# A change to a kernel

A Trainium2 kernel in raw Bass. Each change is traced through the code before it is run; then its result is given, and at the end why.

## The kernel

This version passes the check below. Parts that the changes do not touch are left out, as marked.

~~~python
from contextlib import ExitStack
import concourse.bass as bass
from concourse import mybir
# ... lines 4 to 9 stand in the diff
P = 128
LN_EPS = 1e-5
RMS_EPS = 1e-5
QUANT_FLOOR = 1e-5
QMAX = 127.0
MASKED_SCORE = 1e-9
MAGIC = 12582912.0
def xattn_bitffn_kernel(nc, x, ctx_in, mask, wq, bq, wk, bk, wv, bv, wo, bo, w1, b1, w2, b2, out):
    NB, S, D = x.shape
    S2 = ctx_in.shape[1]
    F = w1.shape[0]
    HD = 32
    HG = P // HD
    G = D // P
    T = S // P
    KD = D // P
    KF = F // P
    U = G * T
    CH = 512
    FC = F // CH
# ... lines 30 to 32 left out
    with ExitStack() as stack:
        def sb(name, shape, dt=F32):
            return stack.enter_context(nc.sbuf_tensor(name, shape, dt))
# ... lines 36 to 39 left out
        ident = sb("ident", [P, P])
        ident_b = sb("ident_b", [P, P], BF16)
        ones = sb("ones", [P, P])
        neg_half = sb("neg_half", [P, T])
# ... lines 44 to 79 stand in the diff
        bn1 = sb("bn1", [P, T, 6])
        mv1 = sb("mv1", [P, T, 2])
# ... lines 82 to 85 left out
        ln2 = sb("ln2", [P, 5, T])
        y = sb("y", [P, T, D])
# ... lines 88 to 105 stand in the diff
            wo_full x2_ready ln2_part ln2_stats ln2_math
            y_ready y_abs y_scales y_magic qx_ready x2b2_ready
            f_full f_evac gelu_done sq_done h_abs h_rms h_scales h_magic qh_ready""".split()
# ... lines 109 to 115 stand in the diff
                   f_full=8 * T, f_evac=8 * T, gelu_done=T, sq_done=T, h_abs=T, h_rms=2 * T, h_scales=4 * T,
                   h_magic=T, qh_ready=T)
        credit = dict(f_evac=2, qh_ready=2, out0=16, out1=16)
        def wait(eng, name, batch, k):
            v = batch * per[name] + (k + credit.get(name, 0))
            if not isinstance(v, int) or v > 0:
                eng.wait_ge(s[name], v)
# ... lines 123 to 128 left out
        QO = [("q", 0), ("q", 1), ("q", 2), ("o", 0), ("q", 3), ("o", 1), ("o", 2), ("o", 3)]
        FU = []
        for t in range(T + 1):
            if t < T:
                FU += [("xT", t, 0)] + [("z", t, c) for c in range(FC)]
# ... lines 134 to 198 stand in the diff
                return ps_f[n % 2]
            def ffn_xT(b, t):
                wait(pe, "qx_ready", b, t + 1)
                bank = f_bank(b, ("xT", t, 0))[:].bitcast(BF16)
                for k in range(KD):
                    last = nc.tensor.transpose(bank[:, k * P:(k + 1) * P], q_x[:, t, k * P:(k + 1) * P], ident_b[:])
                last.then_inc(s["f_full"], 1)
            def ffn_up(b, t):
                wait(pe, "f_evac", b, FU.index(("xT", t, 0)) + 1)
# ... lines 208 to 214 stand in the diff
                wait(pe, "qh_ready", b, t + 1)
                for j in range(2):
# ... lines 217 to 230 stand in the diff
                if piece == 1:
                    ffn_xT(b, t)
                elif piece == 2:
                    ffn_up(b, t)
                    if t > 0:
# ... lines 236 to 254 stand in the diff
                    last.then_inc(s["pt_full"], 1)
            def before_units(a, first):
                wait(pe, "ctx_loaded", a, 16)
                wait(pe, "x2_ready", a - 1, 3)
                for k in range(KD):
                    last = nc.tensor.transpose(ps_s[0][:, k * S2:(k + 1) * S2], ctx_s[:, k * P:(k + 1) * P],
# ... lines 261 to 267 stand in the diff
                if first:
                    pe.wait_ge(s["wk_in"], 16)
                    pe.wait_ge(s["wv_in"], 16)
                for g in range(G):
                    for k in range(KD):
                        last = nc.tensor.matmul(ps_s[1][:, g * S2:(g + 1) * S2], wk_s[:, k, g * P:(g + 1) * P],
                                                ctxT[:, k], start=(k == 0), stop=(k == KD - 1))
                last.then_inc(s["kv_full"], 1)
                for k in range(KD):
                    last = nc.tensor.matmul(ps_s[0][0:S2, :], ctxT[:, k], wv_s[:, k], start=(k == 0),
                                            stop=(k == KD - 1))
                last.then_inc(s["kv_full"], 1)
            def scores(a, u):
                g, t = divmod(u, T)
                if u == 0:
                    wait(pe, "kv_evac", a, 3)
                elif u >= 2:
                    wait(pe, "exp_done", a, u - 1)
                if t == 0:
                    wait(pe, "qo_evac", a, QO.index(("q", g)) + 1)
                nc.tensor.matmul(ps_s[u % 2][:, 0:GK], qT[:, g, t * P:(t + 1) * P], kblk[:, g],
                                 start=True, stop=True).then_inc(s["sc_full"], 1)
            def transpose_probs(a, u):
# ... lines 291 to 296 stand in the diff
                last.then_inc(s["pt_full"], 1)
# ... lines 298 to 303 stand in the diff
                    last = nc.tensor.matmul(ps_a[n % 2][i * HD:(i + 1) * HD, :], v_s[:, h * HD:(h + 1) * HD],
                                            probT[0:S2, g % 2, i], start=True, stop=True)
# ... lines 306 to 322 stand in the diff
                if attention:
                    before_units(a, first)
                for u in range(U):
                    g, t = divmod(u, T)
                    if attention:
# ... lines 328 to 333 stand in the diff
                        if u >= 2:
# ... lines 335 to 340 stand in the diff
                    if more:
                        transpose_xn(a + 1, (0, 1))
                    attend(a, G - 1)
                    if more:
                        transpose_xn(a + 1, (2, 3))
                    project_out(a, (0, 1), first)
                if ffn:
                    ffn_hT(b, T - 1)
                    ffn_down(b, T - 1)
                if attention:
# ... lines 351 to 370 stand in the diff
                step(b)
            step(NB - 2, more=False)
            step(NB - 1, attention=False)
        @block.scalar
        def _(act):
# ... lines 376 to 382 stand in the diff
                                   ps_t[n % 2][0:S2, :].rearrange("p (h q) -> p h q", h=HG)
                                   ).then_inc(s["pt_evac"], 1)
            def evac_qo(a, what, g):
                n = QO.index((what, g))
                wait(act, "qo_full", a, n + 1)
                if what == "q":
# ... lines 389 to 395 stand in the diff
                    last = nc.scalar.activation(prob[:, u % 3, i * S2:(i + 1) * S2],
                                                ps_s[u % 2][:, i * S2:(i + 1) * S2], ACT.Exp,
                                                bias=nmax[:, u % 4, i:i + 1], accum_out=psums[:, u % 4, i:i + 1])
                last.then_inc(s["exp_done"], 1)
            def gelu(b, t):
# ... lines 401 to 409 stand in the diff
                for u in range(U):
                    g, t = divmod(u, T)
                    if attention:
# ... lines 413 to 418 stand in the diff
                        if u >= 2:
# ... lines 420 to 425 stand in the diff
                    if more:
                        evac_pt(a + 1, 0)
                        evac_pt(a + 1, 1)
                    evac_qo(a, "o", G - 1)
# ... lines 430 to 440 stand in the diff
            step(NB - 1, attention=False)
# ... lines 442 to 475 stand in the diff
                v.bn_stats(out=bn1[:, t], in_=xn[:, t]).then_inc(s["ln1_part"], 1)
                wait_apart(dve, "ln1_part", a, t + 1)
                v.bn_aggr(out=mv1[:, t], in_=bn1[:, t]).then_inc(s["ln1_stats"], 1)
            def ln1_apply(a, t):
                wait(dve, "ln1_rstd", a, 1)
                v.tensor_scalar(xn[:, t], xn[:, t], mv1[:, t, 0:1], rstd1[:, t:t + 1], ALU.subtract, ALU.mult
# ... lines 482 to 488 stand in the diff
                              ).then_inc(s["kv_evac"], 1)
                wait(dve, "kv_full", a, 2)
                for i in range(HG):
                    r = slice(i * HD, (i + 1) * HD)
                    last = v.tensor_tensor(kblk[r, :, i], ps_s[1][r, 0:G * S2].rearrange("p (g c) -> p g c", g=G),
# ... lines 494 to 500 stand in the diff
                if u == 0:
                    wait(dve, "hidden_ready", a, 1)
                wait_apart(dve, "sc_full", a, u + 1)
                v.copy_predicated(sc, hidden_key[:, t].unsqueeze(1).to_broadcast([P, HG, S2]),
                                  masked_c[:].unsqueeze(2).to_broadcast([P, HG, S2])).then_inc(s["sc_masked"], 1)
                wait(dve, "sc_masked", a, u + 1)
                v.tensor_reduce(out=nmax[:, u % 4], in_=sc, op=ALU.max, axis=AX_X, negate=True
                                ).then_inc(s["sc_max"], 1)
# ... lines 509 to 521 stand in the diff
                v.bn_aggr(out=mv2[:, t], in_=bn2[:, t]).then_inc(s["ln2_stats"], 1)
            def quantize_x(b):
                wait(dve, "ln2_math", b, 2)
                wait(dve, "out0", b, 0)
                wait(dve, "out1", b, 0)
# ... lines 527 to 529 left out
                for t in range(T):
                    wait(dve, "y_ready", b, t + 1)
                    v.tensor_reduce(out=yq[:, 0, t:t + 1], in_=y[:, t], op=ALU.max, axis=AX_X,
                                    apply_absolute_value=True).then_inc(s["y_abs"], 1)
                wait(dve, "y_abs", b, T)
                wait(dve, "ln2_math", b, 6)
                v.tensor_tensor(yq[:, 1], yq[:, 0], ln2[:, 4], ALU.mult).then_inc(s["y_scales"], 1)
                wait(dve, "y_scales", b, 1)
                v.tensor_scalar(yq[:, 1], yq[:, 1], QUANT_FLOOR, None, ALU.max).then_inc(s["y_scales"], 1)
                wait(dve, "y_scales", b, 2)
                v.reciprocal(yq[:, 2], yq[:, 1]).then_inc(s["y_scales"], 1)
                v.tensor_scalar(y_deq[:], yq[:, 1], w_deq[:, 0:1], None, ALU.mult).then_inc(s["y_scales"], 1)
                wait(dve, "y_scales", b, 4)
                v.tensor_tensor(yq[:, 3], yq[:, 2], ln2[:, 4], ALU.mult).then_inc(s["y_scales"], 1)
                wait(dve, "y_scales", b, 5)
                v.tensor_scalar(yq[:, 3], yq[:, 3], QMAX, None, ALU.mult).then_inc(s["y_scales"], 1)
# ... lines 546 to 549 left out
            def f_bank(b, use):
                n = FU.index(use)
                wait(dve, "f_full", b, n + 1)
# ... lines 553 to 559 stand in the diff
                for c in range(FC):
                    bank = f_bank(b, ("z", t, c))
# ... lines 562 to 564 left out
            def quantize_h(b, t):
                wait(dve, "gelu_done", b, t + 1)
                v.tensor_reduce(out=hs[:, 3, t:t + 1], in_=hid[:, t % 2], op=ALU.max, axis=AX_X,
                                apply_absolute_value=True).then_inc(s["h_abs"], 1)
# ... lines 569 to 573 left out
                v.reciprocal(hs[:, 5, t:t + 1], hs[:, 4, t:t + 1]).then_inc(s["h_scales"], 1)
# ... lines 575 to 581 left out
                v.tensor_scalar(hid[:, t % 2], hid[:, t % 2], hs[:, 6, t:t + 1], MAGIC, ALU.mult, ALU.add
                                ).then_inc(s["h_magic"], 1)
# ... lines 584 to 590 stand in the diff
                if t == 0:
                    wait(dve, "x2b2_ready", b, 1)
                v.scalar_tensor_tensor(y[:, t], bank[:], h_deq[:, t:t + 1], y[:, t], ALU.mult, ALU.add
                                       ).then_inc(s["f_evac"], 1)
            def ffn_piece(b, u):
                t, piece = divmod(u, 4)
# ... lines 597 to 600 left out
                elif piece == 2:
                    evac_up(b, t)
                    if t > 0:
# ... lines 604 to 610 stand in the diff
                    evac_kv(a)
                if ffn:
                    quantize_x(b)
                for u in range(U):
                    if attention:
                        softmax_max(a, u)
                        if u >= 1:
                            softmax_inv(a, u - 1)
                        if next_ln and 8 <= u < 12:
                            ln1_stats(a + 1, u - 8)
                        if next_ln and 12 <= u < 16:
# ... lines 622 to 640 stand in the diff
            v.memset(pinv[:], 0.0).then_inc(s["out1"], credit["out1"])
            v.memset(kblk[:], 0.0).then_inc(s["kblk_zero"], 1)
            for t in range(T):
# ... lines 644 to 656 stand in the diff
            step(NB - 1, attention=False)
        @block.gpsimd
        def _(pool):
            gp = nc.gpsimd
            def ln1_math(a):
                wait_apart(pool, "ln1_stats", a, T)
                gp.tensor_scalar(veps1[:], mv1[:, :, 1], LN_EPS, 1.0, ALU.add, ALU.mult).then_inc(s["ln1_veps"], 1)
                wait(pool, "ln1_veps", a, 1)
# ... lines 665 to 671 stand in the diff
                gp.tensor_scalar(ln2[:, 0], mv2[:, :, 1], LN_EPS, 1.0, ALU.add, ALU.mult).then_inc(s["ln2_math"], 1)
                wait(pool, "ln2_math", b, 1)
                gp.tensor_tensor(ln2[:, 1], ln2[:, 0], neg_half[:], ALU.pow).then_inc(s["ln2_math"], 1)
                wait(pool, "ln2_math", b, 2)
                gp.tensor_tensor(ln2[:, 2], mv2[:, :, 1], ln2[:, 1], ALU.mult).then_inc(s["ln2_math"], 1)
                wait(pool, "ln2_math", b, 3)
                gp.tensor_tensor(ln2[:, 3], ln2[:, 2], ln2[:, 1], ALU.mult).then_inc(s["ln2_math"], 1)
                wait_apart(pool, "ln2_math", b, 4)
                gp.tensor_scalar(ln2[:, 3], ln2[:, 3], RMS_EPS, 1.0, ALU.add, ALU.mult).then_inc(s["ln2_math"], 1)
                wait(pool, "ln2_math", b, 5)
                gp.tensor_tensor(ln2[:, 4], ln2[:, 3], neg_half[:], ALU.pow).then_inc(s["ln2_math"], 1)
            def round_x(b):
# ... lines 684 to 687 left out
                gp.tensor_tensor(y[:], x2[:], b2_row[:].unsqueeze(1).to_broadcast([P, T, D]), ALU.add
                                 ).then_inc(s["x2b2_ready"], 1)
# ... lines 690 to 694 left out
            def rms_h(b, t):
# ... lines 696 to 699 left out
                gp.tensor_tensor(hs[:, 2, t:t + 1], hs[:, 1, t:t + 1], neg_half[:, 0:1], ALU.pow
# ... lines 701 to 719 stand in the diff
                        rms_h(b, u // 4 - 1)
                    if ffn and u % 4 == 1 and u > 1:
                        round_h(b, u // 4 - 1)
            gp.memset(ident[:], 0.0).then_inc(s["consts_pool"], 1)
# ... lines 724 to 726 left out
            pool.wait_ge(s["consts_pool"], 2)
# ... lines 728 to 738 stand in the diff
            step(NB - 2, next_ln=False)
            step(NB - 1, attention=False)
# ... lines 741 to 743 left out
def kernel(**inputs):
    import numpy as _np
# ... lines 746 to 752 stand in the diff
        arrays[f"in_{name}_dram"] = a
# ... lines 754 to 760 left out
~~~

## The check

Each version is built for the chip and then run in the instruction-level simulator with its race detector on. The run must end, and the outputs must be finite and agree with the reference within bounds. A version can fail by a data race, a semaphore race, a deadlock, NaN or inf, wrong values, a read of memory that it has not written, or a refusal by the build. The simulator fills memory that was never written with NaN and refuses most reads of bytes that still belong to an earlier tile. The race detector takes semaphore waits and drains, with what follows from them, as order. Queue order serves between TensorE's matmuls and transposes, except in the row-tile case below; on another engine it does not order a compute instruction's write after an earlier compute instruction's read, whatever the distance. It also counts as data races, when nothing orders them, two engines on one PSUM bank and 32-partition quadrant, reads included; two matmuls from different row tiles of one tiling mode into one bank and quadrant; and two Pool instructions in which different Q7 cores both read or both write the same 16 partitions, the cores being counted from each operand's start partition. A wait on an engine's compute instruction covers its earlier compute instructions. Most reads of SBUF or PSUM bytes last written under another tensor's name are refused, padding included.

## Change 1, to the kernel above

~~~diff
--- before.py
+++ after.py
@@ -4,6 +4,7 @@
 ALU = mybir.AluOpType
 ACT = mybir.ActivationFunctionType
 F32 = mybir.dt.float32
+F32R = mybir.dt.float32r
 BF16 = mybir.dt.bfloat16
 I32 = mybir.dt.int32
 AX_X = mybir.AxisListType.X
@@ -44,36 +45,37 @@
         masked_c = sb("masked_c", [P, 1])
         bq_col = sb("bq_col", [P, G])
         bk_col = sb("bk_col", [P, G])
-        bv_row = sb("bv_row", [P, D])
+        bv_col = sb("bv_col", [P, G])
         bo_row = sb("bo_row", [P, D])
         b1_row = sb("b1_row", [P, F])
         b2_row = sb("b2_row", [P, D])
-        wq_s = sb("wq_s", [P, KD, D])
+        wq_h = sb("wq_h", [P, KD, D], F32R)
+        wq_l = sb("wq_l", [P, KD, D], F32R)
+        wo_h = sb("wo_h", [P, KD, D], F32R)
+        wo_l = sb("wo_l", [P, KD, D], F32R)
         wk_s = sb("wk_s", [P, KD, D])
         wv_s = sb("wv_s", [P, KD, D])
-        wo_s = sb("wo_s", [P, KD, D])
         w1T = sb("w1T", [P, KD, F], BF16)
         w2T = sb("w2T", [P, KF, D], BF16)
         w_abs = sb("w_abs", [P, 2, 4])
         w_mean = sb("w_mean", [P, 2])
         w_inv = sb("w_inv", [P, 2])
         w_deq = sb("w_deq", [P, 2])
-        stage = sb("stage", [P, KD * F])
-        hid = stage[:, 0:2 * F].rearrange("p (r f) -> p r f", r=2)
-        probT = stage[:, 2 * F:4 * F].rearrange("p (r h s) -> p r h s", r=2, h=HG)
-        x_res = sb("x_res", [P, T, D])
+        hid = sb("hid", [P, 2, F])
+        probT = sb("probT", [P, 2, HG, S])
         x2 = sb("x2", [P, T, D])
         xn = sb("xn", [P, T, D])
-        xnT = sb("xnT", [P, KD, S])
+        xnT_h = sb("xnT_h", [P, KD, S], F32R)
+        xnT_l = sb("xnT_l", [P, KD, S], F32R)
         ctx_s = sb("ctx_s", [S2, D])
-        ctxT = sb("ctxT", [P, KD, S2])
         kblk = sb("kblk", [P, G, HG, S2])
         v_s = sb("v_s", [S2, D])
-        mask_s = sb("mask_s", [P, T, S2], I32)
         hidden_key = sb("hidden_key", [P, T, S2], I32)
         qT = sb("qT", [P, G, S])
         prob = sb("prob", [P, 3, GK])
-        oT = qT
+        ctxT = prob[:, 2].rearrange("p (k c) -> p k c", k=KD)
+        oT_h = sb("oT_h", [P, G, S], F32R)
+        oT_l = sb("oT_l", [P, G, S], F32R)
         nmax = sb("nmax", [P, 4, HG])
         psums = sb("psums", [P, 4, HG])
         pinv = sb("pinv", [P, 4, HG])
@@ -88,18 +90,18 @@
         yq = sb("yq", [P, 4, T])
         y_deq = sb("y_deq", [P, T])
         q_x = sb("q_x", [P, T, D], BF16)
-        q_xT = sb("q_xT", [P, 2, KD, P], BF16)
+        q_xT = sb("q_xT", [P, KD, P], BF16)
         hs = sb("hs", [P, 7, T])
         h_deq = sb("h_deq", [P, T])
-        q_h = sb("q_h", [P, 2, F], BF16)
-        q_hT = sb("q_hT", [P, 2, KF, P], BF16)
+        q_h = sb("q_h", [P, F], BF16)
+        q_hT = sb("q_hT", [P, KF, P], BF16)
         ps_s = [psum(f"ps_s{i}", [P, CH]) for i in range(2)]
         ps_t = [psum(f"ps_t{i}", [P, CH]) for i in range(2)]
         ps_a = [psum(f"ps_a{i}", [P, CH]) for i in range(2)]
         ps_f = [psum(f"ps_f{i}", [P, CH]) for i in range(2)]
-        names = """wq_in wk_in wv_in wo_in w1_in w2_in bias_in bias_col_in x_loaded res_loaded ctx_loaded mask_loaded out0 out1
+        names = """wq_in wk_in wv_in wo_in piece0_in piece1_in wq_high wq_split wo_high wo_split bias_in bias_col_in x_loaded res_loaded ctx_loaded mask_loaded out0 out1
             consts_pool consts_dve waits_over bias_ready
-            w_abs_done w_sum_full w_scaled w_clipped w_magic wT_full wT_evac w_stats kblk_zero
+            w_abs_done w_sum_full w_clipped w_magic wT_full wT_evac w_stats kblk_zero xT_low oT_low
             ln1_part ln1_stats ln1_veps ln1_rstd xn_ready xres_ready hidden_ready
             kv_full kv_evac pt_full pt_evac qo_full qo_evac
             sc_full sc_masked sc_max exp_done inv_ready prob_ready
@@ -109,7 +111,7 @@
         s = {n: sem(n) for n in names}
         per = dict(x_loaded=16, res_loaded=16, ctx_loaded=16, mask_loaded=16, out0=32, out1=32,
                    ln1_part=T, ln1_stats=T, ln1_veps=1, ln1_rstd=1, xn_ready=T, xres_ready=1, hidden_ready=1,
-                   kv_full=3, kv_evac=3, pt_full=KD + U, pt_evac=KD + U, qo_full=2 * G, qo_evac=2 * G,
+                   kv_full=3, kv_evac=3, pt_full=KD + U, pt_evac=KD + U, qo_full=2 * G, qo_evac=2 * G, xT_low=KD, oT_low=G,
                    sc_full=U, sc_masked=U, sc_max=U, exp_done=U, inv_ready=U, prob_ready=U,
                    wo_full=T, x2_ready=T, ln2_part=T, ln2_stats=T, ln2_math=6,
                    y_ready=T, y_abs=T, y_scales=6, y_magic=T, qx_ready=T, x2b2_ready=1,
@@ -134,65 +136,102 @@
             if t > 0:
                 FU += [("hT", t - 1, 0), ("hT", t - 1, 1), ("y", t - 1, 0)]
         x_v = x.rearrange("b (t p) d -> b p t d", p=P)
+        w1_v = w1.rearrange("(j c p) d -> j p c d", p=P, c=KF // 4)
+        w2_v = w2.rearrange("(j p) f -> j p f", p=P)
+        WP = 4
         mask_v = mask.rearrange("b o (t p) k -> (b o) p t k", p=P)
         out_v = out.rearrange("b (t p) d -> b t p d", p=P)
         block = stack.enter_context(nc.Block())
         @block.sync
         def _(sp):
             sp.dma_start(xn[:], x_v[0]).then_inc(s["x_loaded"], 16)
-            sp.dma_start(x_res[:], x_v[0]).then_inc(s["res_loaded"], 16)
             sp.dma_start(ctx_s[:], ctx_in[0]).then_inc(s["ctx_loaded"], 16)
-            sp.dma_start(mask_s[:], mask_v[0]).then_inc(s["mask_loaded"], 16)
-            for name, w, dst in (("wk_in", wk, wk_s), ("wv_in", wv, wv_s), ("wq_in", wq, wq_s)):
+            sp.dma_start(y[:], wq.rearrange("(k p) n -> p k n", p=P)).then_inc(s["wq_in"], 16)
+            for v, dst in ((bq, bq_col), (bk, bk_col), (bv, bv_col)):
+                sp.dma_start(dst[:], v.rearrange("(g p) -> p g", p=P), allow_slow_non_contiguous=True
+                             ).then_inc(s["bias_col_in"], 16)
+            for name, w, dst in (("wk_in", wk, wk_s), ("wv_in", wv, wv_s)):
                 sp.dma_start(dst[:], w.rearrange("(k p) n -> p k n", p=P)).then_inc(s[name], 16)
-            sp.dma_start(stage[:].rearrange("p (c d) -> p c d", c=KF),
-                         w1.rearrange("(c p) d -> p c d", p=P)).then_inc(s["w1_in"], 16)
-            for v, dst in ((bv, bv_row), (bo, bo_row), (b1, b1_row), (b2, b2_row)):
+            sp.dma_start(hidden_key[:], mask_v[0]).then_inc(s["mask_loaded"], 16)
+            def load_piece(n):
+                if 2 <= n < 2 * WP + 2:
+                    sp.wait_ge(s["w_abs_done"], n - 1)
+                elif n >= 2:
+                    sp.wait_ge(s["wT_full"], 4 * (n - 2 * WP - 1))
+                m, j = divmod(n % (2 * WP), WP)
+                if m == 0:
+                    dst, src = hid[:, n % 2].rearrange("p (c d) -> p c d", d=D), w1_v[j]
+                else:
+                    dst, src = hid[:, n % 2], w2_v[j]
+                sp.dma_start(dst, src).then_inc(s[f"piece{n % 2}_in"], 16)
+            load_piece(0)
+            load_piece(1)
+            sp.wait_ge(s["wq_split"], 1)
+            sp.dma_start(y[:], wo.rearrange("(k p) n -> p k n", p=P)).then_inc(s["wo_in"], 16)
+            for v, dst in ((bo, bo_row), (b1, b1_row), (b2, b2_row)):
                 sp.dma_start(dst[:], v.rearrange("(a d) -> a d", a=1).to_broadcast([P, v.shape[0]])
                              ).then_inc(s["bias_in"], 16)
-            sp.dma_start(wo_s[:], wo.rearrange("(k p) n -> p k n", p=P)).then_inc(s["wo_in"], 16)
-            sp.wait_ge(s["wT_full"], KD * FC)
-            sp.dma_start(stage[:].rearrange("p (c f) -> p c f", c=KD),
-                         w2.rearrange("(c p) f -> p c f", p=P)).then_inc(s["w2_in"], 16)
+            sp.dma_start(x2[:], x_v[0]).then_inc(s["res_loaded"], 16)
             def prefetch(a):
                 wait(sp, "kv_full", a, 1)
                 sp.dma_start(ctx_s[:], ctx_in[bass.ds(a + 1, 1)].rearrange("a k d -> (a k) d")
                              ).then_inc(s["ctx_loaded"], 16)
-                wait(sp, "hidden_ready", a, 1)
-                sp.dma_start(mask_s[:], mask_v[bass.ds(a + 1, 1)].rearrange("a p t k -> (a p) t k")
-                             ).then_inc(s["mask_loaded"], 16)
                 wait(sp, "pt_full", a, KD)
                 sp.dma_start(xn[:], x_v[bass.ds(a + 1, 1)].rearrange("a p t d -> (a p) t d")
                              ).then_inc(s["x_loaded"], 16)
+            def prefetch_mask(a):
+                wait(sp, "sc_masked", a, U)
+                sp.dma_start(hidden_key[:], mask_v[bass.ds(a + 1, 1)].rearrange("a p t k -> (a p) t k")
+                             ).then_inc(s["mask_loaded"], 16)
             def prefetch_residual(a):
-                wait(sp, "x2_ready", a, T)
-                sp.dma_start(x_res[:], x_v[bass.ds(a + 1, 1)].rearrange("a p t d -> (a p) t d")
+                wait(sp, "x2b2_ready", a, 1)
+                sp.dma_start(x2[:], x_v[bass.ds(a + 1, 1)].rearrange("a p t d -> (a p) t d")
                              ).then_inc(s["res_loaded"], 16)
             def store(b):
                 for t in range(T):
                     wait(sp, "f_evac", b, FU.index(("y", t, 0)) + 1)
                     sp.dma_start(out_v[bass.ds(b, 1), t].rearrange("a p d -> (a p) d"), y[:, t]
                                  ).then_inc(s[f"out{t % 2}"], 16)
+            for n in range(2, 2 * WP):
+                load_piece(n)
             prefetch(0)
-            prefetch_residual(0)
+            for n in range(2 * WP, 4 * WP):
+                load_piece(n)
+            prefetch_mask(0)
             with sp.Fori(0, NB - 2) as b:
+                prefetch_residual(b)
                 prefetch(b + 1)
                 store(b)
-                prefetch_residual(b + 1)
+                prefetch_mask(b + 1)
+            prefetch_residual(NB - 2)
             store(NB - 2)
             store(NB - 1)
             wait(sp, "out0", NB - 1, per["out0"])
             wait(sp, "out1", NB - 1, per["out1"])
         @block.tensor
         def _(pe):
-            def transpose_weights(base, blocks):
-                for n, ins in enumerate(blocks):
-                    n += base
-                    if n >= 2:
-                        pe.wait_ge(s["wT_evac"], n - 1)
-                    for j, w in enumerate(ins):
-                        last = nc.tensor.transpose(ps_f[n % 2][:, j * P:(j + 1) * P], w, ident[:])
+            def sum_weights():
+                pe.wait_ge(s["w_abs_done"], 2 * WP)
+                nc.tensor.matmul(ps_f[0][:, 0:2 * WP], ones[:], w_abs[:].rearrange("p m j -> p (m j)"),
+                                 start=True, stop=True).then_inc(s["w_sum_full"], 1)
+            def transpose_piece(n):
+                m, j = divmod(n, WP)
+                pe.wait_ge(s["w_magic"], n + 1)
+                for q in range(4):
+                    i = 4 * n + q
+                    if i >= 2:
+                        pe.wait_ge(s["wT_evac"], i - 1)
+                    else:
+                        pe.wait_ge(s["w_stats"], 1)
+                    for c in range(4):
+                        col = c * D + q * P if m == 0 else (4 * q + c) * P
+                        last = nc.tensor.transpose(ps_f[i % 2][:, c * P:(c + 1) * P], hid[:, n % 2, col:col + P],
+                                                   ident[:])
                     last.then_inc(s["wT_full"], 1)
+            def product3(bank, k, kinds, last_k):
+                for i, (a, b) in enumerate(kinds):
+                    last = nc.tensor.matmul(bank, a, b, start=(k == 0 and i == 0), stop=(last_k and i == 2))
+                return last
             def f_bank(b, use):
                 n = FU.index(use)
                 wait(pe, "f_evac", b, n - 1)
@@ -208,7 +247,7 @@
                 for c in range(FC):
                     bank = f_bank(b, ("z", t, c))
                     for k in range(KD):
-                        last = nc.tensor.matmul(bank[:], q_xT[:, t % 2, k], w1T[:, k, c * CH:(c + 1) * CH],
+                        last = nc.tensor.matmul(bank[:], q_xT[:, k], w1T[:, k, c * CH:(c + 1) * CH],
                                                 start=(k == 0), stop=(k == KD - 1))
                     last.then_inc(s["f_full"], 1)
             def ffn_hT(b, t):
@@ -217,14 +256,14 @@
                     bank = f_bank(b, ("hT", t, j))[:].bitcast(BF16)
                     for i in range(8):
                         f = 8 * j + i
-                        last = nc.tensor.transpose(bank[:, i * P:(i + 1) * P], q_h[:, t % 2, f * P:(f + 1) * P],
+                        last = nc.tensor.transpose(bank[:, i * P:(i + 1) * P], q_h[:, f * P:(f + 1) * P],
                                                    ident_b[:])
                     last.then_inc(s["f_full"], 1)
             def ffn_down(b, t):
                 wait(pe, "f_evac", b, FU.index(("hT", t, 1)) + 1)
                 bank = f_bank(b, ("y", t, 0))
                 for f in range(KF):
-                    last = nc.tensor.matmul(bank[:], q_hT[:, t % 2, f], w2T[:, f], start=(f == 0), stop=(f == KF - 1))
+                    last = nc.tensor.matmul(bank[:], q_hT[:, f], w2T[:, f], start=(f == 0), stop=(f == KF - 1))
                 last.then_inc(s["f_full"], 1)
             def ffn_piece(b, u):
                 t, piece = divmod(u, 4)
@@ -236,19 +275,27 @@
                         ffn_hT(b, t - 1)
                 elif piece == 3 and t > 0:
                     ffn_down(b, t - 1)
+            def bank_of_o(a, n):
+                what, g = QO[n - 2]
+                if what == "o":
+                    wait(pe, "oT_low", a if n >= 2 else a - 1, g + 1)
             def project_q(a, g):
                 n = QO.index(("q", g))
                 wait(pe, "qo_evac", a, n - 1)
+                bank_of_o(a, n)
                 if g == 0:
-                    wait(pe, "pt_evac", a, KD)
+                    wait(pe, "xT_low", a, KD)
                 for k in range(KD):
-                    last = nc.tensor.matmul(ps_a[n % 2][:], wq_s[:, k, g * P:(g + 1) * P], xnT[:, k],
-                                            start=(k == 0), stop=(k == KD - 1))
+                    wh, wl = wq_h[:, k, g * P:(g + 1) * P], wq_l[:, k, g * P:(g + 1) * P]
+                    last = product3(ps_a[n % 2][:], k, ((wh, xnT_h[:, k]), (wh, xnT_l[:, k]), (wl, xnT_h[:, k])),
+                                    k == KD - 1)
                 last.then_inc(s["qo_full"], 1)
             def transpose_xn(a, blocks):
                 wait(pe, "xn_ready", a, T)
                 for k in blocks:
                     wait(pe, "pt_evac", a, k - 1)
+                    if k >= 2:
+                        wait(pe, "xT_low", a, k - 1)
                     for t in range(T):
                         last = nc.tensor.transpose(ps_t[k % 2][:, t * P:(t + 1) * P], xn[:, t, k * P:(k + 1) * P],
                                                    ident[:])
@@ -261,7 +308,7 @@
                                                ident[0:S2, 0:S2])
                 last.then_inc(s["kv_full"], 1)
                 if first:
-                    pe.wait_ge(s["wq_in"], 16)
+                    pe.wait_ge(s["wq_split"], 1)
                 project_q(a, 0)
                 wait(pe, "kv_evac", a, 1)
                 wait(pe, "x2_ready", a - 1, T)
@@ -291,6 +338,8 @@
                 n = KD + u
                 wait(pe, "prob_ready", a, u + 1)
                 wait(pe, "pt_evac", a, n - 1)
+                if u < 2:
+                    wait(pe, "xT_low", a, KD)
                 for i in range(HG):
                     last = nc.tensor.transpose(ps_t[n % 2][0:S2, i * P:(i + 1) * P],
                                                prob[:, u % 3, i * S2:(i + 1) * S2], ident[:])
@@ -298,6 +347,7 @@
             def attend(a, g):
                 n = QO.index(("o", g))
                 wait(pe, "qo_evac", a, n - 1)
+                bank_of_o(a, n)
                 wait(pe, "pt_evac", a, KD + T * (g + 1))
                 for i in range(HG):
                     h = g * HG + i
@@ -306,17 +356,18 @@
                 last.then_inc(s["qo_full"], 1)
             def project_out(a, tiles, first):
                 if tiles[0] == 0:
-                    wait(pe, "qo_evac", a, 2 * G)
+                    wait(pe, "oT_low", a, G)
                     if first:
-                        pe.wait_ge(s["wo_in"], 16)
+                        pe.wait_ge(s["wo_split"], 1)
                 for t in tiles:
                     if t < 2:
                         wait(pe, "exp_done", a, U - 1 + t)
                     else:
                         wait(pe, "x2_ready", a, t - 1)
                     for k in range(KD):
-                        last = nc.tensor.matmul(ps_s[t % 2][:], oT[:, k, t * P:(t + 1) * P], wo_s[:, k],
-                                                start=(k == 0), stop=(k == KD - 1))
+                        oh, ol = oT_h[:, k, t * P:(t + 1) * P], oT_l[:, k, t * P:(t + 1) * P]
+                        last = product3(ps_s[t % 2][:], k, ((oh, wo_h[:, k]), (oh, wo_l[:, k]), (ol, wo_h[:, k])),
+                                        k == KD - 1)
                     last.then_inc(s["wo_full"], 1)
             def step(b, attention=True, ffn=True, first=False, more=True):
                 a = b + 1
@@ -328,6 +379,10 @@
                         scores(a, u)
                     if ffn:
                         ffn_piece(b, u)
+                    if first and u == U // 2:
+                        sum_weights()
+                    if first and u > U // 2:
+                        transpose_piece(u - U // 2 - 1)
                     if attention:
                         if t == 0 and g + 1 < G:
                             project_q(a, g + 1)
@@ -335,6 +390,8 @@
                             transpose_probs(a, u - 2)
                         if t == 2 and g > 0:
                             attend(a, g - 1)
+                if first:
+                    transpose_piece(2 * WP - 1)
                 if attention:
                     transpose_probs(a, U - 2)
                     transpose_probs(a, U - 1)
@@ -351,20 +408,6 @@
                     project_out(a, (2, 3), first)
             pe.wait_ge(s["consts_pool"], 2)
             pe.wait_ge(s["consts_dve"], 1)
-            for m in range(2):
-                pe.wait_ge(s["w_abs_done"], m + 1)
-                if m:
-                    pe.wait_ge(s["wT_evac"], KD * FC)
-                nc.tensor.matmul(ps_f[0][:, 0:4], ones[:], w_abs[:, m], start=True, stop=True
-                                 ).then_inc(s["w_sum_full"], 1)
-                pe.wait_ge(s["w_magic"], m + 1)
-                if m == 0:
-                    transpose_weights(0, [[stage[:, c * D + k * P:c * D + (k + 1) * P] for c in range(4 * q, 4 * q + 4)]
-                                          for k in range(KD) for q in range(FC)])
-                else:
-                    transpose_weights(KD * FC, [[stage[:, c * F + f * P:c * F + (f + 1) * P] for c in range(KD)]
-                                                for f in range(KF)])
-            pe.wait_ge(s["wT_evac"], KD * FC + KF)
             transpose_xn(0, range(KD))
             step(-1, ffn=False, first=True)
             with pe.Fori(0, NB - 2) as b:
@@ -376,7 +419,7 @@
             def evac_pt(a, n):
                 wait(act, "pt_full", a, n + 1)
                 if n < KD:
-                    nc.scalar.copy(xnT[:, n], ps_t[n % 2][:]).then_inc(s["pt_evac"], 1)
+                    nc.scalar.copy(xnT_h[:, n], ps_t[n % 2][:]).then_inc(s["pt_evac"], 1)
                 else:
                     g, t = divmod(n - KD, T)
                     nc.scalar.copy(probT[0:S2, g % 2, :, t * P:(t + 1) * P],
@@ -389,7 +432,8 @@
                     nc.scalar.activation(qT[:, g], ps_a[n % 2][:], ACT.Identity, bias=bq_col[:, g:g + 1],
                                          scale=SCALE).then_inc(s["qo_evac"], 1)
                 else:
-                    nc.scalar.copy(oT[:, g], ps_a[n % 2][:]).then_inc(s["qo_evac"], 1)
+                    nc.scalar.activation(oT_h[:, g], ps_a[n % 2][:], ACT.Identity, bias=bv_col[:, g:g + 1]
+                                         ).then_inc(s["qo_evac"], 1)
             def exps(a, u):
                 wait(act, "sc_max", a, u + 1)
                 for i in range(HG):
@@ -401,9 +445,29 @@
                 wait(act, "f_evac", b, FU.index(("z", t, FC - 1)) + 1)
                 nc.scalar.activation(hid[:, t % 2], hid[:, t % 2], ACT.Gelu).then_inc(s["gelu_done"], 1)
                 wait(act, "gelu_done", b, t + 1)
-                nc.scalar.activation(q_h[:, t % 2], hid[:, t % 2], ACT.Square, accum_out=hs[:, 0, t:t + 1]
+                if t > 0:
+                    wait(act, "f_full", b, FU.index(("hT", t - 1, 1)) + 1)
+                nc.scalar.activation(q_h[:], hid[:, t % 2], ACT.Square, accum_out=hs[:, 0, t:t + 1]
                                      ).then_inc(s["sq_done"], 1)
-            def step(b, attention=True, ffn=True, more=True):
+            def sum_abs(n):
+                act.wait_ge(s[f"piece{n % 2}_in"], 16 * (n // 2 + 1))
+                if n:
+                    act.wait_ge(s["w_abs_done"], n)
+                m, j = divmod(n, WP)
+                nc.scalar.activation(q_h[:], hid[:, n % 2], ACT.Abs, accum_out=w_abs[:, m, j:j + 1]
+                                     ).then_inc(s["w_abs_done"], 1)
+            def evac_piece(n):
+                m, j = divmod(n, WP)
+                for q in range(4):
+                    i = 4 * n + q
+                    act.wait_ge(s["wT_full"], i + 1)
+                    if m == 0:
+                        dst, src = w1T[:, q, j * CH:(j + 1) * CH], ps_f[i % 2][:]
+                    else:
+                        dst = w2T[:, 4 * q:4 * q + 4, j * P:(j + 1) * P]
+                        src = ps_f[i % 2][:].rearrange("p (c d) -> p c d", c=4)
+                    nc.scalar.activation(dst, src, ACT.Copy, bias=-MAGIC).then_inc(s["wT_evac"], 1)
+            def step(b, attention=True, ffn=True, more=True, first=False):
                 a = b + 1
                 if attention:
                     evac_qo(a, "q", 0)
@@ -413,6 +477,13 @@
                         exps(a, u)
                     if ffn and t == 3:
                         gelu(b, g)
+                    if first and u < U // 2:
+                        sum_abs(u)
+                    if first and u == U // 2:
+                        act.wait_ge(s["wo_in"], 16)
+                        nc.scalar.copy(wo_h[:], y[:]).then_inc(s["wo_high"], 1)
+                    if first and u > U // 2:
+                        evac_piece(u - U // 2 - 1)
                     if attention:
                         if t == 0 and g + 1 < G:
                             evac_qo(a, "q", g + 1)
@@ -420,6 +491,8 @@
                             evac_pt(a, KD + u - 2)
                         if t == 2 and g > 0:
                             evac_qo(a, "o", g - 1)
+                if first:
+                    evac_piece(2 * WP - 1)
                 if attention:
                     evac_pt(a, KD + U - 2)
                     evac_pt(a, KD + U - 1)
@@ -430,11 +503,12 @@
                     if more:
                         evac_pt(a + 1, 2)
                         evac_pt(a + 1, 3)
-            act.wait_ge(s["bias_ready"], 1)
-            act.wait_ge(s["wT_full"], KD * FC + KF)
             for k in range(KD):
                 evac_pt(0, k)
-            step(-1, ffn=False)
+            act.wait_ge(s["wq_in"], 16)
+            nc.scalar.copy(wq_h[:], y[:]).then_inc(s["wq_high"], 1)
+            act.wait_ge(s["bias_ready"], 1)
+            step(-1, ffn=False, first=True)
             with act.Fori(0, NB - 2) as b:
                 step(b)
             step(NB - 2, more=False)
@@ -442,34 +516,33 @@
         @block.vector
         def _(dve):
             v = nc.vector
-            def prepare_weights(m, w_in, n_evac):
-                dve.wait_ge(s[w_in], 16)
-                v.tensor_reduce(out=w_abs[:, m], in_=stage[:].rearrange("p (a b) -> p a b", a=4), op=ALU.add, axis=AX_X,
-                                apply_absolute_value=True).then_inc(s["w_abs_done"], 1)
-                dve.wait_ge(s["w_sum_full"], m + 1)
-                v.tensor_reduce(out=w_mean[:, m:m + 1], in_=ps_f[0][:, 0:4], op=ALU.add, axis=AX_X
+            def weight_scales():
+                dve.wait_ge(s["w_sum_full"], 1)
+                v.tensor_reduce(out=w_mean[:], in_=ps_f[0][:, 0:2 * WP].rearrange("p (m j) -> p m j", m=2), op=ALU.add,
+                                axis=AX_X).then_inc(s["w_stats"], 1)
+                dve.wait_ge(s["w_stats"], 1)
+                v.tensor_scalar(w_mean[:], w_mean[:], 1.0 / (D * F), QUANT_FLOOR, ALU.mult, ALU.max
                                 ).then_inc(s["w_stats"], 1)
-                dve.wait_ge(s["w_stats"], 4 * m + 1)
-                v.tensor_scalar(w_mean[:, m:m + 1], w_mean[:, m:m + 1], 1.0 / (D * F), QUANT_FLOOR, ALU.mult, ALU.max
-                                ).then_inc(s["w_stats"], 1)
-                dve.wait_ge(s["w_stats"], 4 * m + 2)
-                v.reciprocal(w_inv[:, m:m + 1], w_mean[:, m:m + 1]).then_inc(s["w_stats"], 1)
-                v.tensor_scalar(w_deq[:, m:m + 1], w_mean[:, m:m + 1], 1.0 / QMAX, None, ALU.mult
-                                ).then_inc(s["w_stats"], 1)
-                dve.wait_ge(s["w_stats"], 4 * m + 4)
-                v.tensor_scalar(stage[:], stage[:], w_inv[:, m:m + 1], 1.0, ALU.mult, ALU.min
+                dve.wait_ge(s["w_stats"], 2)
+                v.reciprocal(w_inv[:], w_mean[:]).then_inc(s["w_stats"], 1)
+                v.tensor_scalar(w_deq[:], w_mean[:], 1.0 / QMAX, None, ALU.mult).then_inc(s["w_stats"], 1)
+                dve.wait_ge(s["w_stats"], 4)
+            def quantize_piece(n):
+                m = n // WP
+                dve.wait_ge(s[f"piece{n % 2}_in"], 16 * (WP + n // 2 + 1))
+                v.tensor_scalar(hid[:, n % 2], hid[:, n % 2], w_inv[:, m:m + 1], 1.0, ALU.mult, ALU.min
                                 ).then_inc(s["w_clipped"], 1)
-                dve.wait_ge(s["w_clipped"], m + 1)
-                v.tensor_scalar(stage[:], stage[:], -1.0, MAGIC, ALU.max, ALU.add).then_inc(s["w_magic"], 1)
-                for n in range(n_evac):
-                    i = m * KD * FC + n
-                    dve.wait_ge(s["wT_full"], i + 1)
-                    if m == 0:
-                        k, q = divmod(n, FC)
-                        dst = w1T[:, k, q * CH:(q + 1) * CH]
-                    else:
-                        dst = w2T[:, n]
-                    v.tensor_scalar(dst, ps_f[i % 2][:], -MAGIC, None, ALU.add).then_inc(s["wT_evac"], 1)
+                dve.wait_ge(s["w_clipped"], n + 1)
+                v.tensor_scalar(hid[:, n % 2], hid[:, n % 2], -1.0, MAGIC, ALU.max, ALU.add).then_inc(s["w_magic"], 1)
+            def xT_low(a, k):
+                wait(dve, "pt_evac", a, k + 1)
+                v.tensor_tensor(xnT_l[:, k], ps_t[k % 2][:], xnT_h[:, k].bitcast(F32), ALU.subtract
+                                ).then_inc(s["xT_low"], 1)
+            def oT_low(a, g):
+                n = QO.index(("o", g))
+                wait(dve, "qo_evac", a, n + 1)
+                v.scalar_tensor_tensor(oT_l[:, g], ps_a[n % 2][:], bv_col[:, g:g + 1], oT_h[:, g].bitcast(F32),
+                                       ALU.add, ALU.subtract).then_inc(s["oT_low"], 1)
             def ln1_stats(a, t):
                 if t == 0:
                     wait(dve, "x_loaded", a, 16)
@@ -482,7 +555,7 @@
                                 ).then_inc(s["xn_ready"], 1)
             def hide(a):
                 wait(dve, "mask_loaded", a, 16)
-                v.tensor_scalar(hidden_key[:], mask_s[:], 0.0, None, ALU.is_equal).then_inc(s["hidden_ready"], 1)
+                v.tensor_scalar(hidden_key[:], hidden_key[:], 0.0, None, ALU.is_equal).then_inc(s["hidden_ready"], 1)
             def evac_kv(a):
                 wait(dve, "kv_full", a, 1)
                 v.tensor_copy(ctxT[:], ps_s[0][:, 0:KD * S2].rearrange("p (k c) -> p k c", k=KD)
@@ -494,7 +567,7 @@
                                            bk_col[r].unsqueeze(2).to_broadcast([HD, G, S2]), ALU.add)
                 last.then_inc(s["kv_evac"], 1)
                 wait(dve, "kv_full", a, 3)
-                v.tensor_tensor(v_s[:], ps_s[0][0:S2, :], bv_row[0:S2], ALU.add).then_inc(s["kv_evac"], 1)
+                v.tensor_copy(v_s[:], ps_s[0][0:S2, :]).then_inc(s["kv_evac"], 1)
             def softmax_max(a, u):
                 g, t = divmod(u, T)
                 sc = ps_s[u % 2][:, 0:GK].rearrange("p (h c) -> p h c", h=HG)
@@ -509,13 +582,11 @@
             def softmax_inv(a, u):
                 wait(dve, "exp_done", a, u + 1)
                 v.reciprocal(pinv[:, u % 4], psums[:, u % 4]).then_inc(s["inv_ready"], 1)
-            def residual(a, t, ffn):
+            def residual(a, t):
                 wait(dve, "wo_full", a, t + 1)
                 if t == 0:
                     wait(dve, "xres_ready", a, 1)
-                    if ffn:
-                        wait(dve, "x2b2_ready", a - 1, 1)
-                v.tensor_tensor(x2[:, t], ps_s[t % 2][:], x_res[:, t], ALU.add).then_inc(s["x2_ready"], 1)
+                v.tensor_tensor(x2[:, t], ps_s[t % 2][:], x2[:, t], ALU.add).then_inc(s["x2_ready"], 1)
                 wait(dve, "x2_ready", a, t + 1)
                 v.bn_stats(out=bn2[:, t], in_=x2[:, t]).then_inc(s["ln2_part"], 1)
                 wait_apart(dve, "ln2_part", a, t + 1)
@@ -553,7 +624,7 @@
                 return ps_f[n % 2]
             def evac_xT(b, t):
                 bank = f_bank(b, ("xT", t, 0))[:].bitcast(BF16)
-                v.tensor_copy(q_xT[:, t % 2], bank[:, 0:KD * P].rearrange("p (k q) -> p k q", k=KD)
+                v.tensor_copy(q_xT[:], bank[:, 0:KD * P].rearrange("p (k q) -> p k q", k=KD)
                               ).then_inc(s["f_evac"], 1)
             def evac_up(b, t):
                 wait(dve, "qh_ready", b, t - 1)
@@ -584,7 +655,7 @@
             def evac_hT(b, t):
                 for j in range(2):
                     bank = f_bank(b, ("hT", t, j))[:].bitcast(BF16)
-                    v.tensor_copy(q_hT[:, t % 2, 8 * j:8 * j + 8], bank.rearrange("p (k q) -> p k q", k=8)
+                    v.tensor_copy(q_hT[:, 8 * j:8 * j + 8], bank.rearrange("p (k q) -> p k q", k=8)
                                   ).then_inc(s["f_evac"], 1)
             def evac_down(b, t):
                 bank = f_bank(b, ("y", t, 0))
@@ -604,7 +675,7 @@
                         evac_hT(b, t - 1)
                 elif piece == 3 and t > 0:
                     evac_down(b, t - 1)
-            def step(b, attention=True, ffn=True, next_ln=True):
+            def step(b, attention=True, ffn=True, next_ln=True, first=False):
                 a = b + 1
                 if attention:
                     hide(a)
@@ -622,19 +693,34 @@
                             ln1_apply(a + 1, u - 12)
                     if ffn:
                         ffn_piece(b, u)
+                    if attention and u % T == 2 and u > T:
+                        oT_low(a, u // T - 1)
+                    if first and u == U // 2:
+                        dve.wait_ge(s["wo_high"], 1)
+                        v.tensor_tensor(wo_l[:], y[:], wo_h[:].bitcast(F32), ALU.subtract).then_inc(s["wo_split"], 1)
+                        weight_scales()
+                    if first and u >= U // 2:
+                        quantize_piece(u - U // 2)
                 if attention:
                     softmax_inv(a, U - 1)
                 if ffn:
                     quantize_h(b, T - 1)
                 if attention:
-                    residual(a, 0, ffn)
-                    residual(a, 1, ffn)
+                    if next_ln:
+                        xT_low(a + 1, 0)
+                        xT_low(a + 1, 1)
+                    oT_low(a, G - 1)
+                    if next_ln:
+                        xT_low(a + 1, 2)
+                        xT_low(a + 1, 3)
+                    residual(a, 0)
+                    residual(a, 1)
                 if ffn:
                     evac_hT(b, T - 1)
                     evac_down(b, T - 1)
                 if attention:
-                    residual(a, 2, ffn)
-                    residual(a, 3, ffn)
+                    residual(a, 2)
+                    residual(a, 3)
             v.memset(ones[:], 1.0).then_inc(s["consts_dve"], 1)
             v.memset(masked_c[:], MASKED_SCORE).then_inc(s["f_evac"], credit["f_evac"])
             v.memset(nmax[:], 0.0).then_inc(s["out0"], credit["out0"])
@@ -644,13 +730,15 @@
                 ln1_stats(0, t)
             for t in range(T):
                 ln1_apply(0, t)
-            dve.wait_ge(s["bias_col_in"], 32)
+            for k in range(KD):
+                xT_low(0, k)
+            dve.wait_ge(s["bias_col_in"], 48)
             v.tensor_scalar(bq_col[:], bq_col[:], SCALE, None, ALU.mult).then_inc(s["bias_ready"], 1)
-            prepare_weights(0, "w1_in", KD * FC)
-            prepare_weights(1, "w2_in", KF)
-            dve.wait_ge(s["bias_in"], 64)
+            dve.wait_ge(s["wq_high"], 1)
+            v.tensor_tensor(wq_l[:], y[:], wq_h[:].bitcast(F32), ALU.subtract).then_inc(s["wq_split"], 1)
             dve.wait_ge(s["kblk_zero"], 1)
-            step(-1, ffn=False)
+            step(-1, ffn=False, first=True)
+            dve.wait_ge(s["bias_in"], 48)
             with dve.Fori(0, NB - 2) as b:
                 step(b)
             step(NB - 2, next_ln=False)
@@ -665,7 +753,7 @@
                 gp.tensor_tensor(rstd1[:], veps1[:], neg_half[:], ALU.pow).then_inc(s["ln1_rstd"], 1)
             def add_bo(a):
                 wait(pool, "res_loaded", a, 16)
-                gp.tensor_tensor(x_res[:], x_res[:], bo_row[:].unsqueeze(1).to_broadcast([P, T, D]), ALU.add
+                gp.tensor_tensor(x2[:], x2[:], bo_row[:].unsqueeze(1).to_broadcast([P, T, D]), ALU.add
                                  ).then_inc(s["xres_ready"], 1)
             def ln2_math(b):
                 wait_apart(pool, "ln2_stats", b, T)
@@ -701,19 +789,18 @@
                                  ).then_inc(s["h_rms"], 1)
             def round_h(b, t):
                 wait_apart(pool, "h_magic", b, t + 1)
-                gp.tensor_scalar(q_h[:, t % 2], hid[:, t % 2], 1.0, -MAGIC, ALU.mult, ALU.add
+                gp.tensor_scalar(q_h[:], hid[:, t % 2], 1.0, -MAGIC, ALU.mult, ALU.add
                                  ).then_inc(s["qh_ready"], 1)
             def step(b, attention=True, ffn=True, next_ln=True):
                 a = b + 1
                 if ffn:
                     ln2_math(b)
-                if attention:
-                    add_bo(a)
-                if ffn:
                     round_x(b)
                 for u in range(1, U + 2):
                     if attention and u <= U:
                         normalize(a, u - 1)
+                    if attention and u == 6:
+                        add_bo(a)
                     if attention and next_ln and u == 12:
                         ln1_math(a + 1)
                     if ffn and u % 4 == 0:
@@ -728,11 +815,9 @@
             gp.tensor_copy(ident_b[:], ident[:]).then_inc(s["consts_pool"], 1)
             gp.memset(neg_half[:], -0.5).then_inc(s["consts_pool"], 1)
             gp.memset(hs[:, 6], 0.0).then_inc(s["qh_ready"], credit["qh_ready"])
-            pool.dma_start(bq_col[:], bq.rearrange("(g p) -> p g", p=P), allow_slow_non_contiguous=True).then_inc(s["bias_col_in"], 16)
-            pool.dma_start(bk_col[:], bk.rearrange("(g p) -> p g", p=P), allow_slow_non_contiguous=True).then_inc(s["bias_col_in"], 16)
             pool.wait_ge(s["consts_pool"], 4)
             ln1_math(0)
-            pool.wait_ge(s["bias_in"], 64)
+            pool.wait_ge(s["bias_in"], 48)
             step(-1, ffn=False)
             with pool.Fori(0, NB - 2) as b:
                 step(b)
@@ -746,7 +831,7 @@
     import concourse.bacc as _bacc
     from concourse import mybir as _mybir
     from concourse.bass_utils import run_bass_kernel_spmd as _run
-    nc = _bacc.Bacc("TRN2", target_bir_lowering=False, num_devices=1)
+    nc = _bacc.Bacc("TRN2", target_bir_lowering=False, num_devices=1, dynamic_dma_scratch_size=1024)
     arrays, args = {}, []
     for name in _INS:
         a = _np.ascontiguousarray(inputs[name])
~~~

### Trace

1. The hunks, in order.
- F32R type added.
- Buffers: `bv_row` becomes `bv_col`; `wq_s`, `wo_s`, `xnT`, `oT` become F32R high/low pairs; `stage`, `x_res`, `mask_s` go; `hid`, `probT` stand alone; `ctxT` is a view of `prob[:, 2]`.
- `q_xT`, `q_h`, `q_hT` lose a slot. Semaphores `piece0_in`, `piece1_in`, `wq_high`, `wq_split`, `wo_high`, `wo_split`, `xT_low`, `oT_low` appear; `per` gets the last two.
- SP: weights in pieces through `hid`; wq and wo through `y`; mask into `hidden_key`; residual into `x2`.
- PE: `sum_weights`, `transpose_piece`, `product3`, `bank_of_o`; the weight prologue goes.
- ACT: `sum_abs`, `evac_piece`, high halves, `bv_col` bias. DVE: low halves, weight scales, pieces. Pool: `add_bo` at u=6 on `x2`. Scratch size 1024.

2. Space. The slices fix S=T·128. With KF=16, FC=4, KD=G=T=4 (`w_abs` of 4, 8 transposes per half of hT, `ps_s` 512 wide), D=512 and F=2048. S2 is not printed; `HG*S2 <= 512` allows up to 128.
Bytes apart from S2-sized tensors: idents and `ones` 1280; rows 12288; four F32R weights 32768; wk, wv 16384; w1T, w2T 32768; hid, probT 32768; x2, xn 16384; xnT pair 16384; ctx_s, v_s 4096; qT 8192; oT pair 16384; y 8192; q_x, q_xT, q_h, q_hT 13312. Sum 211200, plus about 0.9 KiB of small tiles.
S2-sized: kblk 64·S2, hidden_key 16·S2, prob 48·S2, so 128·S2. S2=64 gives 8192, about 220300 in all; S2=128 gives 16384, about 228500.
The Trainium skill's SBUF page gives 224 KiB active, 229376, less descriptor scratch. If the scratch is 1024 per partition, 228352 remain: S2=64 fits with 8 KB over, S2=128 is over by roughly 100 bytes. The code slices `[0:S2]` and `0:GK` everywhere, which suggests S2 below 128 but does not prove it. The total cannot be closed; this remains a risk.

3. Piece loads. Slot n%2. n=2 waits `w_abs_done` 1 (piece 0 read), n=9 waits 8, n=10 waits `wT_full` 4·(10-9)=4 (second-pass piece 0 transposed), n=15 waits 24 (pieces 0 to 5). Each guards its slot's last reader. `sum_abs` waits 16·(n//2+1); `quantize_piece` waits 16·(4+n//2+1), first 80, last 128. A later load on a slot's semaphore starts only after the earlier wait's consumer has finished, so no count mixes two DMAs.

4. Is the SP order a cycle? Pieces 2 to 7 need ACT at u=0..5. `prefetch(0)` needs `kv_full` 1 and `pt_full` 4, both early. Piece 8 needs `w_abs_done` 7 at ACT u=6. DVE u=8 waits `wo_high` (ACT u=8), `w_sum_full` (PE u=8, after 8 sums), then piece 8. PE u=9 transposes piece 0 on `w_magic` 1; ACT u=9 evacuates. DVE u=10 first waits `qo_evac` for o1; PE reaches `attend(1)` after transposing piece 1, quantized at DVE u=9. Piece 10 needs PE u=9. At u=15, piece 15 needs PE u=14. No cycle.

5. `ps_f`. `sum_weights` writes bank 0; DVE reads it and increments `w_stats`; the first transpose waits `w_stats` 1. i>=2 waits `wT_evac` i-1. The removed final wait on `wT_evac` guarded step 0's first `ffn_xT`. Is it replaced? ACT runs `evac_piece(7)` before `evac_pt(KD + U - 1)`, and `attend(a, G - 1)` on PE waits `pt_evac` KD+16, which covers the evacuation and the w1T, w2T writes.

6. Layout. Piece 0 transposes `c * D + q * P`, giving d-block q and f columns `j*512+c*128`, matching `w1T[:, q, j * CH:...]`. For w2, column block 4q+c lands in `w2T[:, 4q+c, j*P:]`. `ACT.Copy` with `-MAGIC` removes the offset exactly.

7. `y` as staging. `wq_l` is read on DVE and increments `wq_split`; SP waits it before wo. ACT copies on `wo_in`, DVE subtracts on `wo_high`. Later writes of `y` on DVE follow `wo_split` → PE `project_out` → `wo_full` → residual wait, so the write after read is ordered.

8. xT low halves. PE writes `ps_t[k%2]`, ACT copies, DVE subtracts after `pt_evac` k+1, so the two readers do not overlap. k=2 waits `xT_low` 1, k=3 waits 2; `transpose_probs` 0 and 1 wait `xT_low` 4. For the next batch the DVE order 0, 1, oT, 2, 3 equals PE's order. Overwriting xnT waits `pt_full`, behind `project_q` on PE.

9. oT low halves. QO position n uses bank n%2. n=5 (o1) waits o0's low, n=7 waits o1's; n=0 and 1 wait the previous batch's o2 and o3, `-4+3` and `-4+4` for a=0, skipped. DVE runs `oT_low` at u=6, 10, 14 and the tail. `scalar_tensor_tensor` has one PSUM input, as the Trainium skill's PSUM page requires. Bias on o equals bias on v once probabilities are normalized; `bv_col` row i·32 matches head order.

10. F32R operands are written by ACT and DVE into F32R tensors; both matmul operands are F32R, and three products restore the lost bits. `start` is set only at k=0, i=0; `stop` only at the last.

11. `ctxT` in `prob[:, 2]`. `evac_kv` waits `kv_full` 1, after PE transposed unit 14, the last user of slot 2. `exps(2)` follows `scores`, which waits `kv_evac` 3, after both kv matmuls. One tensor name. Closed.

12. `x2`. `prefetch_residual(b)` waits `x2b2_ready`, Pool's last read; DVE's reads precede through `y_magic` (Pool's waits are left out). `add_bo` at u=6 waits `res_loaded`; residual waits `xres_ready`. `hidden_key`: the mask reload waits all 16 `sc_masked`, and `hide` waits the load.

13. Single slots. `q_xT` is rewritten after `f_full` for xT t, behind `ffn_up(t-1)` on PE. `q_hT` likewise behind `ffn_down(t-1)`. `q_h` by ACT waits `f_full` of hT(t-1,1); for t=0 the z `f_evac` covers it. Pool's write follows `sq_done` by way of `rms_h`, whose wait is left out.

14. Forecast. No cycle, race or wrong index appears. The riskiest access is PE's reuse of `ps_f` in step 0, closed by `wait(pe, "pt_evac", a, KD + T * (g + 1))`. The remaining risk is the SBUF total if S2 is 128. A pass is the likelier outcome.

Verdict before the run: it passes the check (chance of passing: 70 in 100).

### Result

The version passed the check.

## Why change 1 passed

A near version deadlocked:

~~~text
DeadlockException: Deadlock detected!
simulate(): machine quiescent with 16 timeline(s) still parked — deadlock:
  Core 0: DVE waits for ACT, ACT waits for PE, PE waits for DVE.
  The program has branches, so an instruction said to be still to come may never run.
  Core 0: DVE is stuck at I-3446 (TensorScalarPtr, kernel.py:543): qo_evac (Sem144) is 11 and must be >= 12. ACT I-2553 (Activation, kernel.py:432) adds 1 on each pass of its loop, and ACT is stuck in that loop at I-2647; 15 more instructions would add to it.
  Core 0: ACT is stuck at I-2647 (TensorCopy, kernel.py:425): pt_full (Sem141) is 28 and must be >= 29. PE I-861 (Matmult, kernel.py:344) adds 1 on each pass
~~~

From that version to this one:

~~~diff
--- before.py
+++ after.py
@@ -446,5 +446,6 @@
                 nc.scalar.activation(hid[:, t % 2], hid[:, t % 2], ACT.Gelu).then_inc(s["gelu_done"], 1)
                 wait(act, "gelu_done", b, t + 1)
-                wait(act, "f_full", b, FU.index(("hT", t - 1, 1)) + 1 if t > 0 else 0)
+                if t > 0:
+                    wait(act, "f_full", b, FU.index(("hT", t - 1, 1)) + 1)
                 nc.scalar.activation(q_h[:], hid[:, t % 2], ACT.Square, accum_out=hs[:, 0, t:t + 1]
                                      ).then_inc(s["sq_done"], 1)
@@ -691,8 +692,8 @@
                         if next_ln and 12 <= u < 16:
                             ln1_apply(a + 1, u - 12)
-                        if u % T == 2 and u > T:
-                            oT_low(a, u // T - 1)
                     if ffn:
                         ffn_piece(b, u)
+                    if attention and u % T == 2 and u > T:
+                        oT_low(a, u // T - 1)
                     if first and u == U // 2:
                         dve.wait_ge(s["wo_high"], 1)
~~~

The place that could most easily have broken is where `oT_low` stands in the DVE step, because it closes a ring through ACT and PE. At u = 6, PE runs `ffn_piece` right after `scores`. `ffn_up(b, 1)` has four z banks to fill over the two `ps_f` banks, and z(1,2), `FU` index 8, needs `f_evac` 7, which is z(1,0) evacuated by DVE's own piece 2. Only afterwards does PE issue `transpose_probs(a, 4)` and `attend(a, 0)`, on which ACT's `evac_qo(a, "o", 0)` depends.

The near version called `oT_low` before `ffn_piece`. Its message fits: DVE I-3446 needs `qo_evac` 12 = 8 + 4, which is o0 (n = 3) of a = 1. ACT I-2647 needs `pt_full` 29 = 20 + 9, which is unit 4 at u = 6. PE's wait is cut off in the message; likely it is in `ffn_up`.

In the passing version `if attention and u % T == 2 and u > T:` comes after `ffn_piece(b, u)`, so DVE evacuates the z banks first and PE goes on. The rule, in-order queues with semaphore waits, comes from the code and the message.

The other difference, the `gelu` wait, asked only for the earlier batch's `f_full` at t = 0, a count of 32 per batch, and probably played no part.

On a chip. No chip run of this version is shown, and a pass in the simulator leaves that open.

The trace in hindsight. No step's conclusion is false here. Step 7 misstates one line: `wq_l` is written on DVE, and it is `y` (with `wq_h`) that the instruction incrementing `wq_split` reads; the ordering it draws from that holds. Step 4 came nearest: it placed `oT_low` against PE and ACT, but only in the first step, where no FFN piece runs. The ring of the near version lies in the steps with attention and FFN together, and no step walked it, so "No cycle" in step 14 had no such check behind it, and its named riskiest access was another one. The result settles step 2's doubt: the kernel fits for the shapes checked, though S2 is still not printed. Step 2's remark on S2 was a guess, and steps 12 and 13 rested in part on left-out Pool lines.

To carry over. When a new wait is put into one engine's in-order queue, trace it in every kind of step, and check that work another engine needs first, such as a bank evacuation, stands ahead of it.
